# A change to a kernel

A Trainium2 kernel in raw Bass. Each change is traced through the code before it is run; then its result is given, and at the end why.

## The inputs

From the reference program:

~~~python
kernel_name = 'mk_sandwich_d2_jaxref_r8_1a3faf'
~~~

The reference program's inputs, by name, type and shape:

~~~text
L0_attn_x: float32 [1, 2048, 128]
L0_attn_WQ: float32 [128, 128]
L0_attn_WK: float32 [128, 128]
L0_attn_WV: float32 [128, 128]
L0_attn_WO: float32 [128, 128]
L0_ffn_fast_b: float32 [16, 16]
L0_ffn_w_fc: float32 [512, 128]
L0_ffn_w_proj: float32 [128, 512]
L0_ffn_u: float32 [512, 16]
L0_ffn_v: float32 [16, 128]
L0_ffn_gate: float32 []
L1_attn_W_in: float32 [512, 128]
L1_attn_conv_w: float32 [256, 1, 4]
L1_attn_conv_b: float32 [256]
L1_attn_W_x: float32 [96, 256]
L1_attn_W_dt: float32 [256, 64]
L1_attn_b_dt: float32 [256]
L1_attn_A_log: float32 [256, 16]
L1_attn_D_param: float32 [256]
L1_attn_W_out: float32 [128, 256]
L1_ffn_W: float32 [128, 128]
L1_ffn_b: float32 [128]
L1_ffn_lora_down: float32 [4, 100]
L1_ffn_lora_up: float32 [50, 4]
L1_ffn_down_aux: float32 [100, 128]
L1_ffn_up_aux: float32 [128, 50]
~~~

## The kernel

This version passes the check below. Parts that the changes do not touch are left out, as marked.

~~~python
from contextlib import ExitStack
import numpy as np
import concourse.bass as bass
from concourse import mybir
ALU = mybir.AluOpType
ACT = mybir.ActivationFunctionType
AX = mybir.AxisListType
F32 = mybir.dt.float32
BF16 = mybir.dt.bfloat16
I32 = mybir.dt.int32
P = 128
S = 2048
D = 128
HEADS, DK = 16, 8
TILES = S // P
CW = 512
CHUNKS = S // CW
TPC = CW // P
QUADS = HEADS // 4
UNITS = CHUNKS * QUADS
HIDDEN, RANK = 512, 16
HT = HIDDEN // P
DI, NST, DTR, CONV = 256, 16, 64, 4
HALVES = DI // P
# ... lines 25 to 29 left out
SPLIT_Q = (0, 0, 1, 1, 0, 2)
SPLIT_K = (0, 1, 0, 1, 2, 0)
ROWS = ROUND * DK
HALF = 64
NORMS = 8
# ... lines 35 to 37 left out
PAIRS = GROUPS // 2
SUBS = 32 // CPG
def build(nc, a):
    ctx = ExitStack()
    with ctx:
        def sb(name, shape, dt=F32):
            return ctx.enter_context(nc.sbuf_tensor(name, shape, dt))
        def sem(name):
            return ctx.enter_context(nc.semaphore(name))
        banks = ctx.enter_context(nc.psum_tensor("bank", [P, 8, CW], F32))
        bank = [banks[:, i, :] for i in range(8)]
# ... lines 49 to 53 left out
        xn = sb("xn", [P, 2, TPC, D])
        xT = sb("xT", [P, 4 + S])
        xTc = [xT[:, 4 + CW * c:4 + CW * (c + 1)] for c in range(CHUNKS)]
        stats = sb("stats", [P, 2 * TILES, 6])
        moments = sb("moments", [P, NORMS * TILES, 2])
        lnvar = sb("lnvar", [P, NORMS * TILES])
        rstd = sb("rstd", [P, NORMS * TILES])
        nrm = sb("nrm", [P, 2, TPC, D])
        arena_q = sb("arena_q", [P, 8192])
# ... lines 63 to 68 left out
        probs = sb("probs", [P, 3, 4, CW])
# ... lines 70 to 74 left out
        oT = sb("oT", [P, 2, CW])
        resid = oT
        rsum = sb("rsum", [P, 2, TPC, 4])
# ... lines 78 to 83 stand in the diff
        dxc = arena_k[:, 4096:8192].rearrange("p (h t) -> p h t", h=2)
        ring = arena_v[:, :].rearrange("p (r t) -> p r t", t=CW)
        NB, NH, NHC = 2, 2, 4
        bu_ring = [ring[:, i:i + 2, :] for i in (0, 2)]
        h_ring = [ring[:, i:i + 2, :] for i in (4, 6)]
        hc_ring = [ring[:, i:i + 2, :] for i in (8, 10, 12, 14)]
        flat = parts[:, :, :, :, :].rearrange("p a m s t -> p (a m s t)")
        b_rep = flat[:, 0:2 * S].bitcast(F32)
# ... lines 92 to 98 left out
        ident = sb("ident", [P, P])
        ident_b = sb("ident_b", [P, P], BF16)
        centre = sb("centre", [P, P])
        w_stats, w_mean = sb("w_stats", [P, 2, 6]), sb("w_mean", [P, 2, 2])
        squares = sb("squares", [P, 3 * TILES])
        ones = sb("ones", [P, P])
# ... lines 105 to 107 left out
        sel = sb("sel", [P, SUBS, P])
        head_rows = sb("head_rows", [P, 2, 2, DK], BF16)
        pick = sb("pick", [P, 2, 3, 2, P], BF16)
# ... lines 111 to 118 stand in the diff
        gate = sb("gate", [P, 1])
        w_in = probs[:, 0, 2, :].rearrange("p (m e) -> p m e", m=4)
        conv_w = sb("conv_w", [P, HALVES, CONV])
        conv_b = sb("conv_b", [P, HALVES])
        w_x = probs[0:96, 0, 3, 0:DI]
# ... lines 124 to 128 left out
        w_out = probs[:, 0, 3, DI:]
        w_l = probs[:, 1, 0, 0:D]
        b_l = sb("b_l", [1, D])
        l_down = sb("l_down", [LR, DDIM])
# ... lines 133 to 147 stand in the diff
        wxT = sb("wxT", [P, HALVES, 96])
        wdtT = sb("wdtT", [DTR, DI])
        woutT = sb("woutT", [P, HALVES, D])
# ... lines 151 to 153 left out
        ldT = probs[0:DDIM, 1, 2, 16:16 + LR]
        luT = probs[0:LR, 1, 2, 32:32 + UDIM]
# ... lines 156 to 158 left out
        wlT = sb("wlT", [P, D])
# ... lines 160 to 162 left out
        y_a, y_b = probs[:, 0, 0:2, :], probs[:, 0, 2, :]
# ... lines 164 to 168 left out
        eps_col = sb("eps_col", [P, 1])
# ... lines 170 to 178 left out
        def prep_bank(n):
            return bank[6 + n % 2]
# ... lines 181 to 186 left out
        y_ps = bank[6]
        tail_ps = bank[7]
        def mamba_bank(c):
# ... lines 190 to 195 stand in the diff
            c, r = divmod(m, GROUPS)
            hf, r = divmod(r, GROUPS // HALVES)
            return c, hf, r % 4, r // 4
        bc_rows = nc.dram_tensor("bc_rows", (2 * NST, S), F32, kind="Internal").ap()
        scratch = nc.dram_tensor("split_parts", (2, 3, P, S), BF16, kind="Internal").ap()
# ... lines 201 to 207 stand in the diff
        lnvar_of = [sem(f"lnvar{k}") for k in range(8)]
        rstd_of = [sem(f"rstd{k}") for k in range(8)]
        dve_step = sem("dve_step")
        act_step = sem("act_step")
        xn_done = [sem(f"xn_done{k}") for k in range(4)]
        xT_ps = [sem(f"xT_ps{k}") for k in range(4)]
        xT_done = [sem(f"xT_done{k}") for k in range(4)]
        prep_dve, prep_pe, prep_act = sem("prep_dve"), sem("prep_pe"), sem("prep_act")
# ... lines 216 to 221 left out
        scales_done, ternary_done = sem("scales_done"), sem("ternary_done")
# ... lines 223 to 225 left out
        sT_ps, exp_done, pv_done, pv_taken = sem("sT_ps"), sem("exp_done"), sem("pv_done"), sem("pv_taken")
        oT_ps, attn_done, attnT_ps, attnT_done = sem("oT_ps"), sem("attn_done"), sem("attnT_ps"), sem("attnT_done")
        wo_ps, sub_done = sem("wo_ps"), sem("sub_done")
        x1_done, x2_done, x3_done, x4_done = (sem(f"x{i}_done") for i in range(1, 5))
# ... lines 230 to 234 left out
        bt_ps, diag_done, bm_ps, bnd_b_done, bnd_abs, bnd_exp, bnd_done = (sem(n) for n in ("bt_ps", "diag_done", "bm_ps", "bnd_b_done", "bnd_abs", "bnd_exp", "bnd_done"))
        over_done, over_ps, flag_done = sem("over_done"), sem("over_ps"), sem("flag_done")
        delta_ps, dxc_in, decay_done, bu_done, h_done, hc_done, hc_used = (
# ... lines 238 to 244 stand in the diff
        squared = {k: sem(f"squared{k}") for k in (5, 6, 7)}
        nrm_done, x_uncentred = sem("nrm_done"), sem("x_uncentred")
        unit = [(u // QUADS, u % QUADS) for u in range(UNITS)]
        pieces = [[(i, m, g) for g in range(c + 1) for i in range(TPC) for m in range(2)] for c, _ in unit]
        steps = [TPC * (c + 1) for c, _ in unit]
# ... lines 250 to 259 left out
        def piece_keys(v, p):
            i, _, g = pieces[v][p]
            return CW if g < unit[v][0] else P * (i + 1)
        def deal_pieces():
# ... lines 264 to 272 left out
            at, done = [], 0
            for s in range(STEPS):
# ... lines 275 to 279 left out
                at.append(order[done:upto])
                done = upto
            return at
        pieces_at = deal_pieces()
        turn_at = [[FIRST - 1]] + [[v for v in range(FIRST, UNITS) if (v, len(pieces[v]) - 1) in pieces_at[s - 1]]
                                   for s in range(1, STEPS)]
        def halves(s):
# ... lines 287 to 292 stand in the diff
            jobs += [("max", u)] * (u < FIRST - 1)
        for u in range(UNITS):
            for j in range(steps[u]):
                s_ = step_base[u] + j
                for half in halves(s_):
                    jobs += [("piece", piece_base[v] + p) for v, p in half]
# ... lines 299 to 304 stand in the diff
            return slot_banks(job_at[kind, n])
        LAG = 3
        step_unit = [(u, j) for u in range(UNITS) for j in range(steps[u])]
        weigh_at = [[] for _ in range(2 * STEPS + LAG + 2)]
        for s_, (u, j) in enumerate(step_unit):
# ... lines 310 to 316 left out
        Y_AT, YOUT_AT, SQUARE5, NORM5, ADD5, SQUARE6, NORM6 = 2, 4, 4, 5, 5, 7, 8
        XT3_AT, TAKE3_AT, FIN_AT, SQUARE7, NORM7, ADD7 = 9, 9, 10, 11, 12, 12
        SUM_LAG = 3
        Q = CHUNKS * PAIRS
        block = ctx.enter_context(nc.Block())
        @block.sync
        def _(sp):
            xr = a["L0_attn_x"][0].rearrange("(i p) e -> p i e", p=P)
            for c in range(CHUNKS):
                sp.dma_start(x[:, TPC * c:TPC * (c + 1), :], xr[:, TPC * c:TPC * (c + 1), :]).then_inc(x_in[c], 16)
                if c == 0:
                    for n, w in enumerate(("WQ", "WK", "WV", "WO")):
                        sp.dma_start(w_qkvo[:, n, :], a[f"L0_attn_{w}"]).then_inc(wqkv_in, 16)
            def pad_keys():
                sp.wait_ge(consts, PADS_SET)
# ... lines 332 to 358 left out
            def stack_q(c):
                for par in range(2):
                    for t in range(ROUND):
                        src = scratch[0, SPLIT_Q[t]].rearrange("(hp par d) t -> par d hp t", par=2, d=DK)[par]
                        row = HALF * par + DK * t
                        sp.dma_start(qs[row:row + DK, c % 2, :, :], src[:, :, CW * c:CW * (c + 1)]).then_inc(stacked[c], 16)
            def stack_k(c):
                for par in range(2):
                    for t in range(ROUND):
                        src = scratch[1, SPLIT_K[t]].rearrange("(hp par d) t -> par d hp t", par=2, d=DK)[par]
# ... lines 369 to 378 left out
            sp.wait_ge(parts_stored[1], 32)
            stack_q(1)
            stack_k(1)
            for u, (c, quad) in enumerate(unit):
                if u in (4, 6):
                    store_parts(u // 2)
                    sp.wait_ge(parts_stored[u // 2], 32)
                    stack_k(u // 2)
                for c2 in range(2, CHUNKS):
                    if u in next(t for t in turn_at[step_base[QUADS * (c2 - 1)]:] if t)[:1]:
                        sp.wait_ge(sT_ps, 4 * step_base[QUADS * (c2 - 1)])
                        stack_q(c2)
                sp.wait_ge(maxT_done, u + 1)
# ... lines 392 to 395 left out
            for c in range(CHUNKS):
                t = slice(CW * c, CW * (c + 1))
                sp.wait_ge(dtl_done, c + 1)
                sp.dma_start(bc_rows[:, t], dtl[DTR:96, c % 2, :]).then_inc(bc_kept, 16)
                sp.wait_ge(bc_kept, 16 * (c + 1))
                for k, dst in enumerate((b_rep, c_rep)):
# ... lines 402 to 411 stand in the diff
                ins.then_inc(consts, 1)
                pool.wait_ge(consts, n)
            chained(nc.gpsimd.memset(ident[:], 1.0), 1)
            chained(nc.gpsimd.affine_select(out=ident[:], in_=ident[:], compare_op=ALU.is_equal, fill=0.0, base=0,
                                            pattern=[[-1, P]], channel_multiplier=1), 2)
            nc.gpsimd.memset(ones[:], 1.0).then_inc(consts, 1)
            nc.gpsimd.memset(xT[:, 0:4], 0.0).then_inc(consts, 1)
            nc.gpsimd.tensor_copy(ident_b[:], ident[:]).then_inc(consts, 1)
            nc.gpsimd.tensor_scalar(centre[:], ident[:], 1.0 / D, None, ALU.subtract).then_inc(consts, 1)
# ... lines 421 to 483 left out
            for u, (c, quad) in enumerate(unit):
# ... lines 485 to 490 left out
                for j in range(TPC * c, steps[u]):
                    s_ = step_base[u] + j
                    q0 = P * (j - TPC * c)
                    for m in range(2):
                        pool.wait_ge(exp_done, 4 * s_ + 2 * m + 2)
                        now = probs[:, s_ % 3, 2 * m:2 * m + 2, q0:q0 + P]
# ... lines 497 to 515 left out
            def gate_y(c, hf):
                now = sz[:, hf, CW * c:CW * (c + 1)]
# ... lines 518 to 520 left out
                pool.wait_ge(y_clip, n)
                nc.gpsimd.tensor_tensor(now, y_a[:, hf, :], now, ALU.mult).then_inc(y_done, 1)
            def add_normed(c, n, done):
                xs = x[:, TPC * c:TPC * (c + 1), :]
                pool.wait_ge(nrm_done, n)
                nc.gpsimd.tensor_tensor(xs, xs, nrm[:, 0, :, :], ALU.add).then_inc(done, 1)
            def weigh_states(q):
                t = slice(CW * (q // PAIRS), CW * (q // PAIRS + 1))
                pool.wait_ge(h_done, 2 * (q + 1))
                if q >= NHC:
                    pool.wait_ge(hc_used, 2 * (q - NHC + 1))
                c_of_t = c_rep[:, t].rearrange("p (a t) -> p a t", a=1).to_broadcast([P, 2, CW])
                nc.gpsimd.tensor_tensor(hc_ring[q % NHC], h_ring[q % NH], c_of_t, ALU.mult).then_inc(hc_done, 1)
            clip_input(0)
            for q in range(Q):
# ... lines 536 to 540 left out
                if q + 1 < Q:
# ... lines 542 to 544 left out
                if i == Y_AT + PAIRS // HALVES:
                    gate_y(c, 0)
                if c and i == ADD5:
# ... lines 548 to 557 stand in the diff
            def transposed_chunk(k, c, src, dst):
                for i in range(TPC):
                    ins = tr(dst[:, P * i:P * (i + 1)], src[:, c % 2, i, :], ident[:, :])
                ins.then_inc(xT_ps[k], 1)
            def first_transpose(c):
                pe.wait_ge(xn_done[0], c + 1)
                if c:
                    pe.wait_ge(xT_done[0], c)
                transposed_chunk(0, c, xn, bank[0])
            def qkv(c):
                pe.wait_ge(xT_done[0], c + 1)
# ... lines 569 to 576 left out
                mm(q_bank(c, 0), w_qkvo[:, 0, :], xTc[c], start=True, stop=True).then_inc(qkv_ps, 1)
                mm(q_bank(c, 1), w_qkvo[:, 1, :], xTc[c], start=True, stop=True).then_inc(qkv_ps, 1)
# ... lines 579 to 604 left out
            def slot(n):
                if n < 2:
                    pe.wait_ge(stack_dve, 4)
                else:
                    pe.wait_ge(prep_act, n - 1)
                return prep_bank(n)
# ... lines 611 to 635 left out
            ins.then_inc(prep_pe, 1)
            first_transpose(3)
            for g in range(2):
# ... lines 639 to 645 left out
                ins.then_inc(prep_pe, 1)
            qkv(3)
            b6 = slot(6)
            mm(b6[0:RANK, 0:D], fbT[:, :], w_v[:, :], start=True, stop=True)
            mm(b6[0:LR, P:2 * P], ldT[:, :], d_aux[:, :], start=True, stop=True,
               skip_group_check=True).then_inc(prep_pe, 1)
            b7 = slot(7)
            pe.wait_ge(prep_act, 7)
            mm(b7[0:UDIM, 0:D], luT[:, :], r1[:, :], start=True, stop=True).then_inc(prep_pe, 1)
            b8 = slot(8)
# ... lines 656 to 675 stand in the diff
            pe.wait_ge(prep_act, PREP_SLOTS)
            pe.wait_ge(consts, VALUES_SET)
            pe.wait_ge(pads, 32)
            pe.wait_ge(stack_act, 4)
            pe.wait_ge(stack_dve, 4)
            def slot_free(kind, n):
                k = job_at[kind, n]
                if k >= 2:
                    kind, n = jobs[k - 2]
                    if kind == "piece":
                        pe.wait_ge(scores_max, n + 1)
                    elif kind == "max":
# ... lines 688 to 693 stand in the diff
                c, quad = unit[v]
                i, m, g = pieces[v][p]
                gp = piece_base[v] + p
                if p == 0 and quad == 0 and c:
                    pe.wait_ge(stacked[c], 16 * 4 * ROUND)
                slot_free("piece", gp)
                b = job_banks("piece", gp)
# ... lines 701 to 723 left out
            def weigh(u, j, part):
# ... lines 725 to 735 left out
                for n in range(4):
                    ins = mm(pv_ps[32 * n:32 * n + 32, lo:hi], vaug[:, j, 4 * quad + n, :],
                             probs[:, s % 3, n, lo:hi], start=(j == 0 and part == 0),
                             stop=(j == steps[u] - 1 and part == 1), tile_position=(0, 32 * n),
                             skip_group_check=True)
                if part == 1:
                    ins.then_inc(pv_done, 1)
            def turn_max(v):
# ... lines 744 to 746 left out
                for i in range(TPC):
                    ins = tr(m16[0:12, P * i:P * (i + 1)], maxparts[:, v % 2, i, :, :].rearrange("p n s -> p (n s)"),
                             ident_b[:, :])
                ins.then_inc(maxT_ps, 1)
            def turn_out(u):
                pe.wait_ge(pv_taken, u + 1)
                slot_free("out", u)
                b = job_banks("out", u)
# ... lines 755 to 760 stand in the diff
                slot_free("project", c)
                b = job_banks("project", c)
                for i in range(TPC):
                    ins = tr(b[:, 0, P * i:P * (i + 1)], attn[:, c % 2, i, :], ident[:, :])
# ... lines 765 to 770 left out
            def up_transpose(c, dst):
                pe.wait_ge(xn_done[1], c + 1)
# ... lines 773 to 778 left out
            for u in range(UNITS):
                pe.wait_ge(max_rows[u % 2], 64 * (u // 2 + 1))
                for j in range(steps[u]):
# ... lines 782 to 790 left out
                    if s_ == EARLY[1] + 4:
                        up_transpose(0, job_banks("project", CHUNKS - 1)[:, 1, :])
                    if j == 2 and u:
# ... lines 794 to 799 stand in the diff
            def up(c, part=range(HT)):
                pe.wait_ge(xT_done[1], c + 1)
                for m in part:
                    if HT * c + m >= 2:
                        pe.wait_ge(relu_done, HT * c + m - 1)
                    mm(bank[1 + m % 2], fcT[:, P * m:P * (m + 1)], xTc[c], start=True, stop=True).then_inc(fc_ps, 1)
            def down(c):
                pe.wait_ge(relu2_done, HT * (c + 1))
                if c:
                    pe.wait_ge(x2_done, c)
                if c >= 2:
                    pe.wait_ge(xT_done[2], c)
# ... lines 812 to 816 left out
            def in_projection(c):
                pe.wait_ge(xT_done[2], c + 1)
# ... lines 819 to 862 left out
            def spread(dst, src, m):
                c, hf, blk, sub = group_of(m)
                rows = slice(32 * blk, 32 * blk + 32)
                return mm(dst, sel[rows, sub, :], src[rows, hf, CW * c:CW * (c + 1)], start=True, stop=True,
                          tile_position=(32 * blk, 0))
# ... lines 868 to 894 left out
            def sum_states(q):
                if q % (PAIRS // HALVES) == 0 and q:
                    pe.wait_ge(y_sum, q // (PAIRS // HALVES))
                if q % (PAIRS // HALVES) == 0:
                    c, hf, _, _ = group_of(2 * q)
                    pe.wait_ge(d_ready, HALVES)
                    mm(y_ps, d_diag[:, hf, :], xc[:, hf, CW * c:CW * (c + 1)], start=True, stop=True)
                pe.wait_ge(hc_done, q + 2)
                for m in range(2 * q, 2 * q + 4):
                    _, _, blk, sub = group_of(m)
                    mm(y_ps[32 * blk:32 * blk + 32, :], gather[:, sub, :], hc_ring[m // 2 % NHC][:, m % 2, :],
                       start=False, stop=(sub == SUBS - 1), tile_position=(0, 32 * blk),
                       skip_group_check=True).then_inc(hc_used, 1)
            def out_projection(c):
                if c:
                    pe.wait_ge(nrm_done, 2 * c)
                for hf in range(HALVES):
                    pe.wait_ge(y_done, 2 * c + hf + 1)
                    for i in range(TPC):
                        t1 = CW * c + P * i
                        ins = mm(tail_ps[:, P * i:P * (i + 1)], sz[:, hf, t1:t1 + P], woutT[:, hf, :],
                                 start=(i == 0 and hf == 0), stop=(hf == HALVES - 1), skip_group_check=True)
                ins.then_inc(yout_ps, 1)
            def last_transpose(c):
                pe.wait_ge(xn_done[3], c + 1)
                transposed_chunk(3, c, xn, tail_ps)
            def last_linear(c):
                pe.wait_ge(xT_done[3], c + 1)
                mm(tail_ps, ones[0:1, :], b_l[:, :].rearrange("p (a e) -> p a e", a=1).to_broadcast([1, TPC, D]),
                   start=True, stop=True)
                for i in range(TPC):
                    ins = mm(tail_ps[:, P * i:P * (i + 1)], xTc[c][:, P * i:P * (i + 1)], wlT[:, :],
                             start=False, stop=True, skip_group_check=True)
                ins.then_inc(fin_ps, 1)
# ... lines 929 to 962 left out
            mm(tail_ps[0:1, 0:1], over[:, :], ones[:, 0:1], start=True, stop=True).then_inc(over_ps, 1)
            pe.wait_ge(flag_done, 1)
            pe.wait_ge(bnd_b_done, 2 * CHUNKS)
            for q in range(Q):
                c, i = divmod(q, PAIRS)
                if q + 1 < Q:
                    spread_both(q + 1)
                if q >= SUM_LAG and q % 2 == 1:
                    sum_states(q - SUM_LAG)
                if c and i == YOUT_AT:
                    out_projection(c - 1)
                if c and i == XT3_AT:
# ... lines 975 to 984 stand in the diff
            def ln_rstd(k, c):
                t = TILES * k + TPC * c
                act.wait_ge(moments_of[k], c + 1)
                f(lnvar[:, t:t + TPC], moments[:, t:t + TPC, 1], ACT.Ln, bias=eps_col[:, 0:1]).then_inc(lnvar_of[k], 1)
                act.wait_ge(lnvar_of[k], c + 1)
                f(rstd[:, t:t + TPC], lnvar[:, t:t + TPC], ACT.Exp, scale=-0.5).then_inc(rstd_of[k], 1)
            def take_xT(k, c, src):
                act.wait_ge(xT_ps[k], c + 1)
                f(xTc[c], src, ACT.Copy).then_inc(xT_done[k], 1)
            def square_tiles(k, c, tile_of):
# ... lines 995 to 997 left out
                ins.then_inc(squared[k], 1)
            def tail_tile(i):
                return tail_ps[:, P * i:P * (i + 1)]
            def square_rstd(k, c):
                t = TILES * k + TPC * c
                n = TILES * (k - 5) + TPC * c
                act.wait_ge(squared[k], c + 1)
                f(lnvar[:, t:t + TPC], squares[:, n:n + TPC], ACT.Ln, bias=eps_col[:, 0:1],
                  scale=1.0 / D).then_inc(lnvar_of[k], 1)
                act.wait_ge(lnvar_of[k], c + 1)
                f(rstd[:, t:t + TPC], lnvar[:, t:t + TPC], ACT.Exp, scale=-0.5).then_inc(rstd_of[k], 1)
                act.wait_ge(rstd_of[k], c + 1)
            def finish_on_act(c, i):
                if i == SQUARE5:
                    act.wait_ge(yout_ps, c + 1)
# ... lines 1013 to 1020 stand in the diff
                        r = TILES * 5 + TPC * c + t
                        ins = f(nrm[:, 0, t, :], tail_tile(t), ACT.Copy, scale=rstd[:, r:r + 1])
                    ins.then_inc(nrm_done, 1)
                if i == SQUARE6:
                    act.wait_ge(x3_done, c + 1)
                    square_tiles(6, c, lambda t: x[:, TPC * c + t, :])
                if i == NORM6:
                    square_rstd(6, c)
                    if c >= 2:
                        act.wait_ge(xT_ps[3], c - 1)
                    for t in range(TPC):
                        r = TILES * 6 + TPC * c + t
                        ins = f(xn[:, c % 2, t, :], x[:, TPC * c + t, :], ACT.Copy, scale=rstd[:, r:r + 1])
                    ins.then_inc(xn_done[3], 1)
                if i == TAKE3_AT:
                    take_xT(3, c, tail_ps)
                if i == SQUARE7:
                    act.wait_ge(fin_ps, c + 1)
# ... lines 1039 to 1046 stand in the diff
                        ins = f(nrm[:, 0, t, :], tail_tile(t), ACT.Identity, scale=rstd[:, r:r + 1],
                                bias=moments[:, TPC * c + t, 0:1])
                    ins.then_inc(nrm_done, 1)
# ... lines 1050 to 1058 left out
            def high_parts(c):
# ... lines 1060 to 1063 left out
                for m in range(2):
                    act.wait_ge(qkv_ps, 3 * c + m + 1)
                    f(parts[:, c % 2, m, 0, :], q_bank(c, m), ACT.Copy).then_inc(hi_done, 1)
            def take_values(c):
                act.wait_ge(qkv_ps, 3 * c + 3)
                f(vaug[:, TPC * c:TPC * (c + 1), :, 0:DK],
                  bank[3].rearrange("p (i h d) -> p i h d", i=TPC, h=HEADS), ACT.Copy).then_inc(v_taken, 1)
# ... lines 1071 to 1074 left out
            def take_stack(m):
                for v in range(2):
                    act.wait_ge(stack_ps, 4 * m + 2 * v + 1)
                    if m == 0:
                        ins = f(stack_to(m, v, 0), banks[:, 1:3, :], ACT.Copy)
                    else:
                        ins = f(stack_to(m, v, 0), banks[:, 1:3, :], ACT.Identity, bias=k_ones[:, 0:1])
                    ins.then_inc(stack_act, 1)
            def took(ins):
                ins.then_inc(prep_act, 1)
# ... lines 1085 to 1109 left out
            act.wait_ge(prep_pe, 3)
# ... lines 1111 to 1115 left out
            act.wait_ge(prep_pe, 4)
# ... lines 1117 to 1122 left out
            for g in range(2):
                act.wait_ge(prep_pe, 5 + g)
# ... lines 1125 to 1127 left out
            act.wait_ge(prep_pe, 7)
            f(q1[:, :], prep_bank(6)[0:RANK, 0:D], ACT.Copy, scale=gate[0:RANK, 0:1])
            took(f(r1[:, :], prep_bank(6)[0:LR, P:2 * P], ACT.Copy))
            act.wait_ge(prep_pe, 8)
            took(f(r2[:, :], prep_bank(7)[0:UDIM, 0:D], ACT.Copy))
# ... lines 1133 to 1142 stand in the diff
                    act.wait_ge(max_rows[u % 2], 64 * (u // 2))
                f(maxT[:, u % 2, :], job_banks("max", u)[:, 0, :].bitcast(BF16)[0:12, 0:CW],
                  ACT.Copy).then_inc(maxT_done, 1)
            def take_out(u):
# ... lines 1147 to 1149 left out
                f(oT[:, u % 2, :], pv_ps, ACT.Copy).then_inc(pv_taken, 1)
            def take_projection(c):
# ... lines 1152 to 1155 left out
                f(attnT[:, :], b[:, 0, :], ACT.Copy).then_inc(attnT_done, 1)
                act.wait_ge(wo_ps, c + 1)
                f(sub[:, TPC * c:TPC * (c + 1), :].rearrange("p i e -> p (i e)"), b[:, 1, :],
                  ACT.Copy).then_inc(sub_done, 1)
            for u in range(FIRST - 1):
                take_max(u)
            for u, (c, _) in enumerate(unit):
                for j in range(steps[u]):
                    s_ = step_base[u] + j
                    q0 = max(0, P * (j - TPC * c))
                    for n in range(4):
# ... lines 1167 to 1169 left out
                        f(probs[:, s_ % 3, n, q0:CW], st_bank[(4 * s_ + n) % 3][:, q0:CW],
                          ACT.Exp, scale=DK ** -0.5).then_inc(exp_done, 1)
                        if n == 1 and j == 1 and u:
                            take_out(u - 1)
                    for v in turn_at[s_]:
# ... lines 1175 to 1180 stand in the diff
            take_out(UNITS - 1)
            for k in range(ROUNDS):
                if in_round(k, 0):
                    for m in range(HT):
                        act.wait_ge(fc_ps, HT * k + m + 1)
                        if k:
                            act.wait_ge(relu2_done, HT * (k - 1) + m + 1)
                        f(relu[:, m, :], bank[1 + m % 2], ACT.Relu).then_inc(relu_done, 1)
# ... lines 1189 to 1201 left out
                if in_round(k, 3):
                    c = k - 3
                    for hf in range(HALVES):
# ... lines 1205 to 1208 left out
                        f(bnd_a[:, hf, :], delta[:, hf, CW * c:CW * (c + 1)], ACT.Exp,
                          scale=a_max[:, hf:hf + 1]).then_inc(bnd_exp, 1)
# ... lines 1211 to 1242 left out
            def decay(q):
                for m in (2 * q, 2 * q + 1):
                    c, hf, blk, sub = group_of(m)
                    g = GROUPS // HALVES * hf + SUBS * blk + sub
                    act.wait_ge(delta_ps, m + 1)
                    f(decay_bank(m), decay_bank(m), ACT.Exp, scale=neg_ag[:, g:g + 1]).then_inc(decay_done, 1)
            def keep_last(q):
# ... lines 1250 to 1253 left out
                f(carry[:, r:r + 2], h_ring[q % NH][:, :, CW - 1], ACT.Copy).then_inc(carry_done, 1)
            def take_y(c, hf):
                act.wait_ge(hc_used, GROUPS * c + GROUPS // HALVES * (hf + 1))
                if c:
                    act.wait_ge(y_done, 2 * c + hf - 1)
                f(y_a[:, hf, :], y_ps, ACT.Copy).then_inc(y_sum, 1)
            decay(0)
            for q in range(Q):
                c, i = divmod(q, PAIRS)
                if q + 1 < Q:
# ... lines 1264 to 1266 left out
                if i == Y_AT + PAIRS // HALVES:
                    take_y(c, 0)
                if c:
# ... lines 1270 to 1277 stand in the diff
            step = [0]
            def chained(ins):
                ins.then_inc(dve_step, 1)
                step[0] += 1
                dve.wait_ge(dve_step, step[0])
            def ln_stats(k, c, tile_of):
                t = TILES * k + TPC * c
# ... lines 1285 to 1291 left out
            def normalised(k, c, tile_of, out):
                t = TILES * k + TPC * c
                dve.wait_ge(rstd_of[k], c + 1)
# ... lines 1295 to 1308 left out
            def post_norm(k, c, tile_of, done):
                t = TILES * k + TPC * c
                dve.wait_ge(rstd_of[k], c + 1)
                for i in range(TPC):
                    xs = x[:, TPC * c + i, :]
# ... lines 1314 to 1333 left out
            def take_stack(m):
                for v_ in range(2):
                    dve.wait_ge(stack_ps, 4 * m + 2 * v_ + 2)
                    if m == 0:
                        ins = v.tensor_copy(stack_to(m, v_, 1), banks[:, 6:8, :])
                    else:
                        ins = v.tensor_scalar(stack_to(m, v_, 1), banks[:, 6:8, :], k_ones[:, 0:1], None, ALU.add)
                    ins.then_inc(stack_dve, 1)
            def weight_scales():
# ... lines 1343 to 1347 left out
                v.tensor_scalar(scl[:, 0, :], scl[:, 1, :], -0.5, None, ALU.mult).then_inc(scales_done, 1)
# ... lines 1349 to 1355 left out
            first_stats(3)
            pre_norm(0, 0, 2)
# ... lines 1358 to 1366 stand in the diff
                    ins = v.tensor_scalar(w_tap[:, k, hf, :], w_in[:, hf, :], conv_w[:, hf, k:k + 1], None, ALU.mult)
            ins.then_inc(prep_dve, 1)
# ... lines 1369 to 1372 left out
            dve.wait_ge(prep_act, 2)
# ... lines 1374 to 1378 left out
            def piece_max(w_, p):
                c, _ = unit[w_]
# ... lines 1381 to 1528 left out
            v.tensor_copy(over_i[:, :], tail_ps[0:1, 0:1]).then_inc(flag_done, 1)
            dve.wait_ge(flag_done, 1)
            sure = dve.value_load(over_i[0:1, 0:1])
            def ready_for_scan(m):
                q = m // 2
                dve.wait_ge(clip_done, q + 1)
                dve.wait_ge(decay_done, m + 1)
                if q >= NH:
                    dve.wait_ge(hc_done, q - NH + 1)
# ... lines 1538 to 1563 stand in the diff
                    if 2 <= q + 1 < Q:
                        scan_input(q + 1)
                    for m in (2 * q, 2 * q + 1):
# ... lines 1567 to 1579 stand in the diff
            def clipped_scan(m):
                h, dec, bu = h_ring[m // 2 % NH][:, m % 2, :], decay_bank(m), bu_ring[m // 2 % NB][:, m % 2, :]
                dve.drain()
# ... lines 1583 to 1616 left out
~~~

## The check

Each version is built for the chip and then run in the instruction-level simulator with its race detector on. The run must end, and the outputs must be finite and agree with the reference within bounds. A version can fail by a data race, a semaphore race, a deadlock, NaN or inf, wrong values, a read of memory that it has not written, or a refusal by the build. The simulator fills memory that was never written with NaN and refuses most reads of bytes that still belong to an earlier tile.

## Change 1, to the kernel above

~~~diff
--- before.py
+++ after.py
@@ -78,6 +78,7 @@
         attn = sb("attn", [P, 2, TPC, D])
         attnT = sb("attnT", [P, CW])
         sub = xT[:, 4:].rearrange("p (i e) -> p i e", e=D)
+        stage_q = arena_q[:, 4096:8192]
         xc = arena_q[:, 0:4096].rearrange("p (h t) -> p h t", h=2)
         sz = arena_q[:, 4096:8192].rearrange("p (h t) -> p h t", h=2)
         delta = arena_k[:, 0:4096].rearrange("p (h t) -> p h t", h=2)
@@ -111,8 +112,8 @@
         k_ones = sb("k_ones", [P, 1])
         gather = sb("gather", [P, SUBS, 32])
         w_qkvo = sb("w_qkvo", [P, 4, D])
-        w_fc = probs[:, 0, 0, :].rearrange("p (m e) -> p m e", m=HT)
-        w_pj = probs[:, 0, 1, :]
+        w_fc = stage_q[:, 0:512].rearrange("p (m e) -> p m e", m=HT)
+        w_pj = stage_q[:, 512:1024]
         fb = sb("fb", [RANK, RANK])
         w_u = sb("w_u", [P, HT, RANK])
         w_v = sb("w_v", [RANK, D])
@@ -133,15 +134,15 @@
         l_up = sb("l_up", [UDIM, LR])
         d_aux = probs[0:DDIM, 1, 0, D:2 * D]
         u_aux = probs[:, 1, 0, 2 * D:2 * D + UDIM]
-        tern_fc = attn[:, 0, :, :]
-        tern_pj = attn[:, 1, :, :].rearrange("p i e -> p (i e)")
+        tern_fc = stage_q[:, 1024:1536].rearrange("p (m e) -> p m e", m=HT)
+        tern_pj = stage_q[:, 1536:2048]
         tmp_w = nrm[:, :, :, :].rearrange("p a i e -> p a (i e)")
         scl = sb("scl", [P, 3, HT + 1])
         fcT = sb("fcT", [P, HIDDEN])
         pjT = sb("pjT", [P, HT, D])
-        uT = probs[0:RANK, 1, 1, :]
+        uT = stage_q[0:RANK, 2048:2560]
         fbT = probs[0:RANK, 1, 2, 0:RANK]
-        q1 = probs[0:RANK, 1, 2, D:2 * D]
+        q1 = stage_q[0:RANK, 2560:2688]
         w_tap = probs[:, 2, 0:2, :].rearrange("p a t -> p (a t)").rearrange("p (k h e) -> p k h e", k=CONV, h=HALVES)
         tapT = sb("tapT", [P, CONV, DI])
         zT = sb("zT", [P, DI])
@@ -190,6 +191,11 @@
             return bank[3] if c else bank[7]
         def bmax_bank(c):
             return bank[1] if c < CHUNKS - 1 else bank[6]
+        LAST, PART = CHUNKS - 1, TPC // 2
+        def part_tiles(g):
+            return [(i, TPC * LAST + i) for i in range(PART * g, PART * (g + 1))]
+        def part_bank(k, g):
+            return bank[2 * k + g]
         def decay_bank(m):
             return bank[2 + m % 4]
         def group_of(m):
@@ -201,7 +207,7 @@
         x_in = [sem(f"x_in{c}") for c in range(CHUNKS)]
         wqkv_in, weights_in = sem("wqkv_in"), sem("weights_in")
         N_WEIGHTS = 22
-        PREP_SLOTS = 11
+        PREP_SLOTS = 9
         consts = sem("consts")
         stats_of = [sem(f"stats{k}") for k in range(8)]
         moments_of = [sem(f"moments{k}") for k in range(8)]
@@ -238,7 +244,7 @@
             sem(n) for n in ("delta_ps", "dxc_in", "decay_done", "bu_done", "h_done", "hc_done", "hc_used"))
         y_done, yout_ps, fin_ps, stored = (sem(n) for n in ("y_done", "yout_ps", "fin_ps", "stored"))
         clip_done, carry_set, carry_done, y_sum, y_clip = (sem(n) for n in ("clip_done", "carry_set", "carry_done", "y_sum", "y_clip"))
-        d_ready = sem("d_ready")
+        d_ready, last_weighed = sem("d_ready"), sem("last_weighed")
         eps_set, pool_step = sem("eps_set"), sem("pool_step")
         masked = sem("masked")
         w_stat, w_centred, x_centred = sem("w_stat"), sem("w_centred"), sem("x_centred")
@@ -287,6 +293,7 @@
             todo = pieces_at[s]
             n = (len(todo) + 1 - s % 2) // 2
             return todo[:n], todo[n:]
+        PREP_AT = ((1, 1), (2, 1))
         jobs = []
         for u in range(FIRST):
             jobs += [("piece", piece_base[u] + p) for p in range(len(pieces[u]))]
@@ -299,6 +306,7 @@
                 jobs += [("max", v) for v in turn_at[s_]]
                 jobs += [("out", u - 1)] * (j == 2 and u > 0)
                 jobs += [("project", u // QUADS - 1)] * (j == 3 and u > 0 and u % QUADS == 0)
+                jobs += [("prep", n) for n, at in enumerate(PREP_AT) if at == (u, j)]
         jobs += [("out", UNITS - 1), ("project", CHUNKS - 1)]
         job_at = {job: k for k, job in enumerate(jobs)}
         def job_banks(kind, n):
@@ -402,10 +410,14 @@
                     rows = bc_rows[NST * k:NST * (k + 1), t].rearrange("(a n) t -> a n t", a=1)
                     sp.dma_start(dst[:, t], rows.to_broadcast([CPG, NST, CW])).then_inc(bc_in[c], 16)
             outr = a["out"][0].rearrange("(i p) e -> p i e", p=P)
-            for c in range(CHUNKS):
+            for c in range(LAST):
                 sp.wait_ge(x4_done, c + 1)
                 sp.dma_start(outr[:, TPC * c:TPC * (c + 1), :], x[:, TPC * c:TPC * (c + 1), :]).then_inc(stored, 16)
-            sp.wait_ge(stored, 16 * CHUNKS)
+            for g in range(2):
+                t = TPC * LAST + PART * g
+                sp.wait_ge(x4_done, LAST + g + 1)
+                sp.dma_start(outr[:, t:t + PART, :], x[:, t:t + PART, :]).then_inc(stored, 16)
+            sp.wait_ge(stored, 16 * (LAST + 2))
         @block.gpsimd
         def _(pool):
             def chained(ins, n):
@@ -548,10 +560,11 @@
                     add_normed(c - 1, 2 * (c - 1) + 1, x3_done)
                 if c and i == ADD7:
                     add_normed(c - 1, 2 * (c - 1) + 2, x4_done)
-            pool.wait_ge(xn_done[3], CHUNKS)
-            for i in range(S // P - TPC, S // P):
-                ins = nc.gpsimd.tensor_scalar(x[:, i, :], x[:, i, :], moments[:, i, 0:1], None, ALU.add)
-            ins.then_inc(x_uncentred, 1)
+            for g in range(2):
+                pool.wait_ge(xn_done[3], LAST + g + 1)
+                for _, n in part_tiles(g):
+                    ins = nc.gpsimd.tensor_scalar(x[:, n, :], x[:, n, :], moments[:, n, 0:1], None, ALU.add)
+                ins.then_inc(x_uncentred, 1)
         @block.tensor
         def _(pe):
             mm, tr = pe.matmul, pe.transpose
@@ -656,20 +669,6 @@
             pe.wait_ge(prep_act, 8)
             mm(b8[:, 0:D], w_l[:, :], centre[:, :], start=True, stop=False)
             mm(b8[:, 0:D], r2[:, :], uaT[:, :], start=False, stop=True).then_inc(prep_pe, 1)
-            b9 = slot(9)
-            pe.wait_ge(ternary_done, 1)
-            for m in range(HT):
-                ins = mm(b9[:, P * m:P * (m + 1)], tern_pj[:, P * m:P * (m + 1)], centre[:, :], start=(m == 0),
-                         stop=(m == HT - 1), skip_group_check=True)
-            ins.then_inc(prep_pe, 1)
-            b10 = slot(10)
-            pe.wait_ge(ternary_done, 2)
-            for m in range(HT):
-                mm(b10[:, P * m:P * (m + 1)], tern_fc[:, m, :], ident[:, :], start=(m == 0), stop=False,
-                   skip_group_check=True)
-                ins = mm(b10[:, P * m:P * (m + 1)], q1[:, :], uT[:, P * m:P * (m + 1)], start=False,
-                         stop=(m == HT - 1), skip_group_check=True)
-            ins.then_inc(prep_pe, 1)
             pe.wait_ge(xT_done[0], CHUNKS)
             pe.wait_ge(parts_done, 2 * CHUNKS)
             pe.wait_ge(v_taken, CHUNKS)
@@ -688,6 +687,8 @@
                         pe.wait_ge(maxT_done, n + 1)
                     elif kind == "out":
                         pe.wait_ge(attn_done, n + 1)
+                    elif kind == "prep":
+                        pe.wait_ge(prep_act, PREP_SLOTS + n + 1)
                     else:
                         pe.wait_ge(sub_done, n + 1)
             def scores(v, p):
@@ -755,6 +756,20 @@
                 for i in range(TPC):
                     ins = tr(b[:, 0, P * i:P * (i + 1)], oT[:, u % 2, P * i:P * (i + 1)], ident[:, :])
                 ins.then_inc(oT_ps, 1)
+            def prepare(n):
+                pe.wait_ge(ternary_done, n + 1)
+                slot_free("prep", n)
+                b = job_banks("prep", n)[:, 0, :]
+                for m in range(HT):
+                    cols = slice(P * m, P * (m + 1))
+                    if n == 0:
+                        ins = mm(b[:, cols], tern_pj[:, cols], centre[:, :], start=(m == 0), stop=(m == HT - 1),
+                                 skip_group_check=True)
+                    else:
+                        mm(b[:, cols], tern_fc[:, m, :], ident[:, :], start=(m == 0), stop=False, skip_group_check=True)
+                        ins = mm(b[:, cols], q1[:, :], uT[:, cols], start=False, stop=(m == HT - 1),
+                                 skip_group_check=True)
+                ins.then_inc(prep_pe, 1)
             def project_out(c):
                 pe.wait_ge(attn_done, QUADS * (c + 1))
                 pe.wait_ge(w_centred, 1)
@@ -794,6 +809,9 @@
                         turn_out(u - 1)
                     if j == 3 and u and u % QUADS == 0:
                         project_out(u // QUADS - 1)
+                    for n, at in enumerate(PREP_AT):
+                        if at == (u, j):
+                            prepare(n)
             for parts_left in weigh_at[2 * STEPS:]:
                 for part in parts_left:
                     weigh(*part)
@@ -975,10 +993,42 @@
                     last_transpose(c - 1)
                 if c and i == FIN_AT:
                     last_linear(c - 1)
-            sum_states(Q - 2)
-            out_projection(CHUNKS - 1)
-            last_transpose(CHUNKS - 1)
-            last_linear(CHUNKS - 1)
+            def last_sums(q):
+                if q < Q - 1:
+                    pe.wait_ge(hc_done, Q - 1)
+                else:
+                    pe.wait_ge(last_weighed, 1)
+                for m in range(2 * q, 2 * q + 2):
+                    _, _, blk, sub = group_of(m)
+                    mm(y_ps[32 * blk:32 * blk + 32, :], gather[:, sub, :], hc_ring[m // 2 % NHC][:, m % 2, :],
+                       start=False, stop=True, tile_position=(0, 32 * blk),
+                       skip_group_check=True).then_inc(hc_used, 1)
+            def last_projection(hf, tiles):
+                for i, n in tiles:
+                    ins = mm(part_bank(0, i // PART)[:, P * i:P * (i + 1)], sz[:, hf, P * n:P * (n + 1)], woutT[:, hf, :],
+                             start=(i % PART == 0 and hf == 0), stop=(hf == HALVES - 1), skip_group_check=True)
+                return ins
+            last_sums(Q - 2)
+            last_sums(Q - 1)
+            pe.wait_ge(y_done, 2 * LAST + 1)
+            last_projection(0, part_tiles(0) + part_tiles(1))
+            for g in range(2):
+                mm(part_bank(2, g)[:, CW // 2 * g:CW // 2 * (g + 1)], ones[0:1, :],
+                   b_l[:, :].rearrange("p (a e) -> p a e", a=1).to_broadcast([1, PART, D]), start=True, stop=True)
+            for g in range(2):
+                pe.wait_ge(y_done, 2 * LAST + g + 2)
+                last_projection(1, part_tiles(g)).then_inc(yout_ps, 1)
+            for g in range(2):
+                pe.wait_ge(xn_done[3], LAST + g + 1)
+                for i, _ in part_tiles(g):
+                    ins = tr(part_bank(1, g)[:, P * i:P * (i + 1)], xn[:, LAST % 2, i, :], ident[:, :])
+                ins.then_inc(xT_ps[3], 1)
+            for g in range(2):
+                pe.wait_ge(xT_done[3], LAST + g + 1)
+                for i, _ in part_tiles(g):
+                    ins = mm(part_bank(2, g)[:, P * i:P * (i + 1)], xTc[LAST][:, P * i:P * (i + 1)], wlT[:, :],
+                             start=False, stop=True, skip_group_check=True)
+                ins.then_inc(fin_ps, 1)
         @block.scalar
         def _(act):
             f = nc.scalar.activation
@@ -1013,8 +1063,6 @@
                     square_tiles(5, c, tail_tile)
                 if i == NORM5:
                     square_rstd(5, c)
-                    if c == CHUNKS - 1:
-                        return
                     if c:
                         act.wait_ge(x4_done, c)
                     for t in range(TPC):
@@ -1039,8 +1087,6 @@
                     square_tiles(7, c, tail_tile)
                 if i == NORM7:
                     square_rstd(7, c)
-                    if c == CHUNKS - 1:
-                        return
                     act.wait_ge(x3_done, c + 1)
                     for t in range(TPC):
                         r = TILES * 7 + TPC * c + t
@@ -1133,10 +1179,10 @@
             middle_parts(3)
             act.wait_ge(prep_pe, 9)
             took(f(wlT[:, :], prep_bank(8)[:, 0:D], ACT.Copy))
-            act.wait_ge(prep_pe, 10)
-            took(f(pjT[:, :, :].rearrange("p m e -> p (m e)"), prep_bank(9), ACT.Copy))
-            act.wait_ge(prep_pe, 11)
-            took(f(fcT[:, :], prep_bank(10), ACT.Copy))
+            def take_prep(n):
+                act.wait_ge(prep_pe, PREP_SLOTS + n + 1)
+                dst = fcT[:, :] if n else pjT[:, :, :].rearrange("p m e -> p (m e)")
+                took(f(dst, job_banks("prep", n)[:, 0, :], ACT.Copy))
             def take_max(u):
                 act.wait_ge(maxT_ps, u + 1)
                 if u >= 2:
@@ -1175,6 +1221,9 @@
                         take_max(v)
                     if j == 3 and u and u % QUADS == 0:
                         take_projection(u // QUADS - 1)
+                    for n, at in enumerate(PREP_AT):
+                        if at == (u, j):
+                            take_prep(n)
                     if s_ in EARLY:
                         for c2 in range(CHUNKS - 1):
                             ln_rstd(1 + EARLY.index(s_), c2)
@@ -1270,8 +1319,27 @@
                     finish_on_act(c - 1, i)
                 if c < CHUNKS - 1:
                     keep_last(q)
-            for i in range(SQUARE5, NORM7 + 1):
-                finish_on_act(CHUNKS - 1, i)
+            def last_rstd(k, g, tile_of):
+                for i, n in part_tiles(g):
+                    s = TILES * (k - 5) + n
+                    ins = f(nrm[:, 1, i, :], tile_of(i, n), ACT.Square, accum_out=squares[:, s:s + 1])
+                ins.then_inc(squared[k], 1)
+                n = part_tiles(g)[0][1]
+                s, t = TILES * (k - 5) + n, TILES * k + n
+                act.wait_ge(squared[k], LAST + g + 1)
+                f(lnvar[:, t:t + PART], squares[:, s:s + PART], ACT.Ln, bias=eps_col[:, 0:1],
+                  scale=1.0 / D).then_inc(lnvar_of[k], 1)
+                act.wait_ge(lnvar_of[k], LAST + g + 1)
+                f(rstd[:, t:t + PART], lnvar[:, t:t + PART], ACT.Exp, scale=-0.5).then_inc(rstd_of[k], 1)
+            for g in range(2):
+                act.wait_ge(yout_ps, LAST + g + 1)
+                last_rstd(5, g, lambda i, n: part_bank(0, g)[:, P * i:P * (i + 1)])
+            for g in range(2):
+                act.wait_ge(x3_done, LAST + g + 1)
+                last_rstd(6, g, lambda i, n: x[:, n, :])
+            for g in range(2):
+                act.wait_ge(fin_ps, LAST + g + 1)
+                last_rstd(7, g, lambda i, n: part_bank(2, g)[:, P * i:P * (i + 1)])
         @block.vector
         def _(dve):
             v = nc.vector
@@ -1358,9 +1426,9 @@
             dve.wait_ge(consts, HEAD_ROWS_SET + 4)
             take_stack(0)
             residual(1)
-            take_stack(1)
             dve.wait_ge(weights_in, 16 * N_WEIGHTS)
             weight_scales()
+            take_stack(1)
             low_parts(1)
             for k in range(CONV):
                 for hf in range(HALVES):
@@ -1538,26 +1606,45 @@
                     dve.wait_ge(carry_done, min(q - NH + 1, Q - PAIRS))
             def start_of(m):
                 return carry[:, m % GROUPS:m % GROUPS + 1]
-            def last_clip():
+            def last_gate():
                 dve.wait_ge(hc_used, GROUPS * CHUNKS)
-                v.tensor_scalar(y_b, y_ps, 50.0, -50.0, ALU.min, ALU.max).then_inc(y_clip, 1)
-            def last_gate():
-                now = sz[:, 1, CW * (CHUNKS - 1):]
-                dve.wait_ge(y_clip, 2 * CHUNKS)
-                v.tensor_tensor(now, y_b, now, ALU.mult).then_inc(y_done, 1)
+                for g in range(2):
+                    t = slice(CW // 2 * g, CW // 2 * (g + 1))
+                    now = sz[:, 1, CW * LAST + t.start:CW * LAST + t.stop]
+                    v.tensor_scalar(y_b[:, t], y_ps[:, t], 50.0, -50.0, ALU.min, ALU.max).then_inc(y_clip, 1)
+                    dve.wait_ge(y_clip, 2 * LAST + 1 + g + 1)
+                    v.tensor_tensor(now, y_b[:, t], now, ALU.mult).then_inc(y_done, 1)
             def last_weigh():
                 q = Q - 1
                 dve.wait_ge(h_done, 2 * Q)
                 dve.wait_ge(hc_used, 2 * (q - NHC + 1))
                 c_of_t = c_rep[:, S - CW:].rearrange("p (a t) -> p a t", a=1).to_broadcast([P, 2, CW])
-                v.tensor_tensor(hc_ring[q % NHC], h_ring[q % NH], c_of_t, ALU.mult).then_inc(hc_done, 1)
-            def last_add(k, done):
-                for i in range(TPC):
-                    n = TILES * k + S // P - TPC + i
-                    xs = x[:, S // P - TPC + i, :]
-                    ins = v.scalar_tensor_tensor(xs, tail_ps[:, P * i:P * (i + 1)], rstd[:, n:n + 1], xs,
+                v.tensor_tensor(hc_ring[q % NHC], h_ring[q % NH], c_of_t, ALU.mult).then_inc(last_weighed, 1)
+            def last_add(k, g, src, done):
+                for i, n in part_tiles(g):
+                    r = TILES * k + n
+                    ins = v.scalar_tensor_tensor(x[:, n, :], src[:, P * i:P * (i + 1)], rstd[:, r:r + 1], x[:, n, :],
                                                  ALU.mult, ALU.add)
                 ins.then_inc(done, 1)
+            def last_chunk():
+                last_gate()
+                for g in range(2):
+                    dve.wait_ge(rstd_of[5], LAST + g + 1)
+                    last_add(5, g, part_bank(0, g), x3_done)
+                for g in range(2):
+                    dve.wait_ge(rstd_of[6], LAST + g + 1)
+                    for i, n in part_tiles(g):
+                        r = TILES * 6 + n
+                        ins = v.tensor_scalar(xn[:, LAST % 2, i, :], x[:, n, :], rstd[:, r:r + 1], None, ALU.mult)
+                    ins.then_inc(xn_done[3], 1)
+                for g in range(2):
+                    t = slice(CW // 2 * g, CW // 2 * (g + 1))
+                    dve.wait_ge(xT_ps[3], LAST + g + 1)
+                    v.tensor_copy(xTc[LAST][:, t], part_bank(1, g)[:, t]).then_inc(xT_done[3], 1)
+                for g in range(2):
+                    dve.wait_ge(rstd_of[7], LAST + g + 1)
+                    dve.wait_ge(x_uncentred, g + 1)
+                    last_add(7, g, part_bank(2, g), x4_done)
             def steps_of_scan(scan):
                 for q in range(Q):
                     c, i = divmod(q, PAIRS)
@@ -1567,13 +1654,7 @@
                         ready_for_scan(m)
                         scan(m)
                 last_weigh()
-                last_clip()
-                last_gate()
-                dve.wait_ge(rstd_of[5], CHUNKS)
-                last_add(5, x3_done)
-                dve.wait_ge(rstd_of[7], CHUNKS)
-                dve.wait_ge(x_uncentred, 1)
-                last_add(7, x4_done)
+                last_chunk()
             def plain_scan(m):
                 v.tensor_tensor_scan(h_ring[m // 2 % NH][:, m % 2, :], decay_bank(m), bu_ring[m // 2 % NB][:, m % 2, :],
                                      start_of(m), ALU.mult, ALU.add).then_inc(h_done, 1)
~~~

### Trace

1. Inventory.
- `stage_q = arena_q[:, 4096:8192]` now holds `w_fc`, `w_pj`, `tern_fc`, `tern_pj`, `uT`, `q1`. They leave `probs` and `attn`.
- `LAST`, `PART`, `part_tiles` and `part_bank` (banks 0 to 5) are new. `PREP_SLOTS` goes from 11 to 9, and `last_weighed` is added.
- `PREP_AT` adds two "prep" jobs. PE slots 9 and 10 become `prepare(n)`, with `take_prep(n)` on ScalarE.
- The output store, the pool un-centring and the last chunk on PE, ScalarE and VectorE are cut into two halves.
- VectorE runs `weight_scales()` before `take_stack(1)`.

2. Staging bytes. `w_fc` 0:512, `w_pj` 512:1024, `tern_fc` 1024:1536, `tern_pj` 1536:2048, `uT` 2048:2560, `q1` 2560:2688: disjoint and below 4096. Does live attention data share them? `stack_q` writes `qs[row, c % 2, :, :]` with 8 head pairs of 512 bf16. Two slots are 8192 bf16, or 4096 fp32 words, half of `arena_q`. The declaration of `qs` is left out, so its half is not visible. The other visible user of the upper half is `sz`, in the later Mamba phase. The names are unchanged, so the left-out writers follow the moved views. The printed lines show no overlap.

3. Semaphore counts of the preparation. `took` now gives 9 increments before attention (slots 0 to 8). PE waits `prep_act >= 9`, so banks 6 and 7 are drained before attention uses them. `prepare(0)` raises `prep_pe` to 10 and `take_prep(0)` waits 9+0+1 = 10; the second pair uses 11. `slot_free` for a job two after prep n waits `prep_act >= 10` or 11. All agree.

4. Do the job order and the PE order match? At (u, j) = (1, 1) `jobs` gets pieces, max, then prep; "out" needs j = 2 and "project" j = 3. PE calls `prepare` at the end of the same step. Unit 0 does not match and the last unit does not match. The order holds, so each prep gets the slot computed for it.

5. Can `take_prep` wait in a circle? ScalarE reaches it after the four exps of that step, whose scores PE issues in the same step, and after `take_max`, which has the same pattern. PE issues `prepare` before any job that waits for its drain. `ternary_done` was formerly awaited before attention began, so its producer did not depend on attention. No cycle appears. The left-out weigh schedule already has to serve `take_out(u - 1)` in that step.

6. Are `fcT` and `pjT` written before use? Two jobs after each prep, PE waits for `prep_act` 10 and then 11, long before `up` and `down` on the same queue. The removed `ternary_done` waits also protected `probs` and `attn` against the exps and attention output. The ternary tiles and their sources moved out of both, so those bytes no longer need that order. `tmp_w` stays in `nrm`; the early users of `nrm` are left out. The first visible ones come after PE has passed `ternary_done` 2.

7. Moving `take_stack(1)`. VectorE waits `weights_in >= 352` first. Could the weight loads depend on stack 1? That wait already preceded `low_parts(1)`, and `parts_stored[1]` follows it, but the issue lines are left out. `weight_scales` prints only work on `scl`. PE `slot(n < 2)` waits `stack_dve` 4, which still comes after the move. Nothing visible closes a loop.

8. Last sums. Q is 64 if the 16-pair layout holds (256 channels, 8 per group, 32 groups). `last_sums(62)` waits `hc_done >= 63`, the pool's pairs; `last_sums(63)` waits `last_weighed`. They add four `hc_used` increments, to 128 = `GROUPS * CHUNKS`. For m = 124 to 127 the sub index is 3, so `stop=True` equals the old expression. The last old loop sum covers pairs 60 and 61.

9. Bank reuse. PE writes banks 0, 1, 4 and 5 after `last_weighed`. VectorE signalled that after `h_done >= 2 * Q`, so every scan has read decay banks 2 to 5, and the inputs behind those scans are finished too. Banks 2 and 3 are written later. Bank 6 is read by VectorE in `last_gate` while PE is elsewhere. Bank 7 serves only chunk 2's tail. Does the half split put two engines in one bank? The hf = 1 matmuls of g = 1 write bank 1 while ScalarE squares bank 0; at k = 7 VectorE reads bank 4 while ScalarE reads bank 5. These are distinct banks, as the Trainium skill's PSUM page requires.

10. Accumulation flags. In bank 0 start comes at i = 0, hf = 0; in bank 1 at i = 2, hf = 0. The i = 1 and 3 columns find clear bits and overwrite, then hf = 1 adds. The PSUM page gives exactly this behaviour. Bias rows start banks 4 and 5 over columns 0:256 and 256:512, and the final matmuls add on the same columns.

11. Gate counts. `y_clip` stands at 7 after the pool; VectorE makes 8 and 9 and waits 2·3+1+g+1 = 8, 9. `y_done`: pool 7, VectorE 8 and 9; PE waits 7, 8, 9. Could a VectorE increment stand in for the pool's seventh? `last_gate` needs `hc_used` 128, hence pool's pair 62, which follows `gate_y(3, 0)` and its wait on pool.

12. Tail chain. `yout_ps`, `squared`, `rstd_of`, `x3_done`, `xn_done[3]`, `xT_ps[3]`, `xT_done[3]` and `fin_ps` hold 3 from earlier chunks, then 4 and 5. Each wait is `LAST + g + 1`. `rstd` index tops at 127 and `squares` at 47, both in range. VectorE now writes `xn[:, 1]` without the old `xT_ps[3]` wait. The chunk 1 transposes that read it precede chunk 2's, which ScalarE awaited in `take_xT` before it released `rstd_of[6]`. That orders it. `xTc[3]` likewise has old readers on PE, which are past.

13. Writes to `x`. VectorE adds tiles, ScalarE squares them, VectorE reads them for `xn` and signals; only then does the pool add the mean to that half. The final add waits `x_uncentred` g+1. The same-engine dependence of `x` to `xn` passes through ScalarE's semaphore, and the `y_b` one through `y_clip`. The store waits `x4_done` 4 and 5, and `stored` totals 5·16 = 80 = 16·(3+2).

14. Weighing. No visible fault remains. The riskiest access is the staging region in `arena_q`, sized clear by the two-slot `stack_q` write. In the tail it is the unguarded `xn` write, closed by `act.wait_ge` inside `take_xT` ahead of `rstd_of[6]`. The left-out weight-load order keeps some doubt about a hang or an overlap. A pass is forecast.

Verdict before the run: it passes the check (chance of passing: 77 in 100).

### Result

The version passed the check. It also gave the right result on a Trainium2 chip.

## Why change 1 passed

A near version failed with a data race:

~~~text
RaceCondition: Single-core race (core 0)
WRITE(probs) without proper synchronization with prior op READ(probs) which is Pool instruction #53, but this WRITE is only synchronized with Pool instructions through #34.
Prior Instruction I-392 :  PL TensorScalarPtr out=[dt.float32@nrm_set+512:[[1024, 128], [1, 128]]] in=[dt.float32@probs_set:[[6144, 128], [1, 128]], dt.float32@scl_set:[[15, 128], [1, 1]]] op0=AluOpType.is_lt reverse0=False op1=AluOpType.bypass reverse1=False apply_transpose=False is_tensor_scalar_addr=False is_scalar_tensor_tensor=False is_tensor_tensor_scan=False negate_second_output=False 
[cut]
~~~

From that version to this one:

~~~diff
--- before.py
+++ after.py
@@ -79,4 +79,5 @@
         attnT = sb("attnT", [P, CW])
         sub = xT[:, 4:].rearrange("p (i e) -> p i e", e=D)
+        stage_q = arena_q[:, 4096:8192]
         xc = arena_q[:, 0:4096].rearrange("p (h t) -> p h t", h=2)
         sz = arena_q[:, 4096:8192].rearrange("p (h t) -> p h t", h=2)
@@ -112,6 +113,6 @@
         gather = sb("gather", [P, SUBS, 32])
         w_qkvo = sb("w_qkvo", [P, 4, D])
-        w_fc = probs[:, 0, 0, :].rearrange("p (m e) -> p m e", m=HT)
-        w_pj = probs[:, 0, 1, :]
+        w_fc = stage_q[:, 0:512].rearrange("p (m e) -> p m e", m=HT)
+        w_pj = stage_q[:, 512:1024]
         fb = sb("fb", [RANK, RANK])
         w_u = sb("w_u", [P, HT, RANK])
@@ -134,13 +135,13 @@
         d_aux = probs[0:DDIM, 1, 0, D:2 * D]
         u_aux = probs[:, 1, 0, 2 * D:2 * D + UDIM]
-        tern_fc = attn[:, 0, :, :]
-        tern_pj = attn[:, 1, :, :].rearrange("p i e -> p (i e)")
+        tern_fc = stage_q[:, 1024:1536].rearrange("p (m e) -> p m e", m=HT)
+        tern_pj = stage_q[:, 1536:2048]
         tmp_w = nrm[:, :, :, :].rearrange("p a i e -> p a (i e)")
         scl = sb("scl", [P, 3, HT + 1])
         fcT = sb("fcT", [P, HIDDEN])
         pjT = sb("pjT", [P, HT, D])
-        uT = probs[0:RANK, 1, 1, :]
+        uT = stage_q[0:RANK, 2048:2560]
         fbT = probs[0:RANK, 1, 2, 0:RANK]
-        q1 = probs[0:RANK, 1, 2, D:2 * D]
+        q1 = stage_q[0:RANK, 2560:2688]
         w_tap = probs[:, 2, 0:2, :].rearrange("p a t -> p (a t)").rearrange("p (k h e) -> p k h e", k=CONV, h=HALVES)
         tapT = sb("tapT", [P, CONV, DI])
~~~

The riskiest place is the ternary preparation. The parent kernel had PE wait for `ternary_done` 1 and 2, and ScalarE for `prep_pe` 10 and 11, before attention, so no exp could overwrite a weight still being read. The change moves both drains to `PREP_AT = ((1, 1), (2, 1))`, inside attention, and that protection goes.

The near version made this move with `w_fc` and `w_pj` still in `probs`. Its message names a Pool `is_lt` that reads `probs` and writes `nrm`. The start of `probs` fits the first tile of `w_fc`, and `nrm` is `tmp_w`. The unsynchronised WRITE(probs) is likely ScalarE's `f(probs[:, s_ % 3, n, q0:CW], ...)`; the visible text does not name that instruction. The writer was ordered only through Pool #34, the reader is #53.

`w_fc = stage_q[:, 0:512]...` and `w_pj = stage_q[:, 512:1024]` remove the shared bytes. `uT` and `q1` leave `probs`, and `tern_fc` and `tern_pj` leave `attn`, too. PE now reads `uT`, `q1` and `tern_fc` at (2, 1), after attention has begun writing those buffers; it reads `tern_pj` at (1, 1), before the first `turn_out`. Leaving only those four in place was not run. The deciding rule comes from the code and the message: an ordering wait may go only if the bytes it guarded no longer overlap or something else, such as another wait or an explicit drain, orders them.

The trace in hindsight. The forecast was right. Step 6 decided it: it saw that the removed `ternary_done` waits also guarded `probs` and `attn`, and that the moved tiles no longer need them. Step 9, "Bank 7 serves only chunk 2's tail", holds only for the time of chunk 3: before that `tail_ps` also serves the tails of chunks 0 and 1 and the `over_ps` flag. Step 14, "sized clear by the two-slot `stack_q` write", is false: 8192 bf16 fill 4096 words, but the size does not show which half, as step 2 says. Steps 2, 5 and 7 rested on left-out lines: the place of `qs`, the weigh schedule and the weight loads. The simulator pass settles these for the check; the chip run adds a right result there.

To carry over. When preparation work is moved past the start of a phase, list the buffers its removed waits guarded, and check that every staged source and result, including those read by Pool, lies outside what the phase writes or is otherwise ordered before those writes.
